# A change to a kernel

A Trainium2 kernel in raw Bass. Each change is traced through the code before it is run; then its result is given, and at the end why.

## The inputs

From the reference program:

~~~python
kernel_name = 'mk_cond_resid_d2_seqx_r4_4a8c89'
_drawn_inputs = setup_inputs
def setup_inputs(seed: int=0):
    np.random.seed(seed)
    _w = jnp.asarray
    def _rec_inputs():
        import jax
        import jax.numpy as jnp
        _rk = jax.random.key(seed)
        x = -7.109e-05 + 0.9999 * jax.random.normal(jax.random.fold_in(_rk, 1), (128, 64, 512), jnp.float32)
        _lenS = 64 - jax.random.randint(jax.random.fold_in(_rk, 7), (128,), 0, max(1, 64 // 4) + 1, jnp.int32)
        _lenS2 = 64 - jax.random.randint(jax.random.fold_in(_rk, 8), (128,), 0, max(1, 64 // 4) + 1, jnp.int32)
        itok_B_0_7 = jax.random.randint(jax.random.fold_in(_rk, 11), (128,), 0, 8, jnp.int32)
        itok_B_1_198 = jax.random.randint(jax.random.fold_in(_rk, 12), (128,), 1, 199, jnp.int32)
        return (x, itok_B_0_7, itok_B_1_198)
    x, itok_B_0_7, itok_B_1_198 = _rec_inputs()
    def _L0_cond_setup():
        import jax, jax.numpy as jnp
        import numpy as np
        B, C, D, T, N_SUBJECTS = (128, 64, 64, 512, 8)
        key = jax.random.key(seed)
        kx, ks, kw = jax.random.split(key, 3)
        x = jax.random.normal(kx, (B, C, T), dtype=jnp.float32)
        subjects = jax.random.randint(ks, (B,), 0, N_SUBJECTS, dtype=jnp.int64)
        weights = jax.random.normal(kw, (N_SUBJECTS, C, D), dtype=jnp.float32) * (1.0 / C ** 0.5)
        return {'x': x, 'subjects': subjects, 'weights': weights}
    _L0_cond_all = _L0_cond_setup()
    _L0_cond_in = {k: v for k, v in _L0_cond_all.items() if k in ('weights',)}
    del _L0_cond_all
    def _L1_cond_setup():
        import jax, jax.numpy as jnp
        import numpy as np
        B, C, T = (128, 64, 512)
        S, D = (200, 64)
        key = jax.random.key(seed)
        k1, k2, k3 = jax.random.split(key, 3)
        x = jax.random.normal(k1, (B, C, T), dtype=jnp.float32)
        conditions = jax.random.randint(k2, (B,), 0, S, dtype=jnp.int64)
        weights = jax.random.normal(k3, (S, C, D), dtype=jnp.float32) / jnp.sqrt(jnp.float32(C))
        return {'x': x, 'conditions': conditions, 'weights': weights}
    _L1_cond_all = _L1_cond_setup()
    _L1_cond_in = {k: v for k, v in _L1_cond_all.items() if k in ('weights',)}
    del _L1_cond_all
    return {'x': x, 'itok_B_0_7': itok_B_0_7, 'itok_B_1_198': itok_B_1_198, 'L0_cond_weights': _L0_cond_in['weights'], 'L1_cond_weights': _L1_cond_in['weights']}
def setup_inputs(seed=0):
    import zlib
    import numpy as np
    out = dict(_drawn_inputs(seed))
    spreads = {}
    factors = {}
    for name, (base, spread) in spreads.items():
        noise = np.random.default_rng([zlib.crc32(name.encode()), seed]).standard_normal(out[name].shape)
        drawn = base * np.exp(spread * noise) if base else spread * noise
        out[name] = jnp.asarray(drawn.astype(out[name].dtype))
    for name, factor in factors.items():
        out[name] = (out[name] * factor).astype(out[name].dtype)
    return out
~~~

## The kernel

This version passes the check below.

~~~python
import concourse.bass as bass
from concourse import mybir
from contextlib import ExitStack
def kernel_body(
    nc: bass.Bass,
    x_dram: bass.AP,
    subject_dram: bass.AP,
    cond_dram: bass.AP,
    w0_dram: bass.AP,
    w1_dram: bass.AP,
    out_dram: bass.AP,
):
    fp32 = mybir.dt.float32
    i32 = mybir.dt.int32
    ALU = mybir.AluOpType
    B, C, T = x_dram.shape
    S0 = w0_dram.shape[0]
    P = 2 * C
    J = 2
    Q = C // J
    SLOT = 4
    SLOTS = B // SLOT
    UNIT = 2 * SLOT
    UNITS = B // UNIT
    BANK = 512
    assert B == P and T == BANK and UNIT * C == BANK
    ROWS = S0 * C // P
    BLOCKS = [(0, 1), (1, 1)] + [(v, 2) for v in range(2, UNITS, 2)]
    M_COLUMNS = 4
    M_RING = 8
    M_BANKS = [6, 4] + [6] * 7
    Y_RING = 3
    TURN = 4
    TURNS = C // TURN
    W1_RING = 6
    EARLY = 2
    POOL = mybir.EngineType.Pool
    DVE = mybir.EngineType.DVE
    HALVES = [slice(0, C), slice(C, P)]
    QUARTERS = [slice(r * Q, (r + 1) * Q) for r in range(SLOT)]
    x_view = x_dram.rearrange("(s b) (p j) t -> (b p) s (j t)", b=SLOT, j=J)
    out_view = out_dram.rearrange("(s b) (q i) t -> (b q) s (i t)", b=SLOT, i=J)
    ctx = ExitStack()
    with ctx:
        def sb(name, shape, dt):
            return ctx.enter_context(nc.sbuf_tensor(name, shape, dt))
        def sem(name):
            return ctx.enter_context(nc.semaphore(name))
        xy = sb("xy", [P, SLOTS, J * T], fp32)
        w0_rows = sb("w0_rows", [P, ROWS, C], fp32)
        w0t = sb("w0t", [P, S0 * C], fp32)
        w1_rows = sb("w1_rows", [B, C, C], fp32)
        w1 = sb("w1", [P, UNITS * SLOT, C], fp32)
        w0b = sb("w0b", [P, UNITS * SLOT, C], fp32)
        m_diag = sb("m_diag", [P, 2, M_RING, J, P], fp32)
        ident = sb("ident", [P, P], fp32)
        mask = sb("mask", [P, 2], fp32)
        cond = sb("cond", [B, 1], i32)
        subjects = sb("subjects", [1, B], i32)
        psum = ctx.enter_context(nc.psum_tensor("psum", [P, 8, BANK], fp32))
        w0_psum = psum[0:C, 7, :]
        s_cond = sem("s_cond")
        s_subjects = sem("s_subjects")
        s_w0_rows = sem("s_w0_rows")
        s_gather = sem("s_gather")
        s_mask = sem("s_mask")
        s_zeros = sem("s_zeros")
        s_ident = sem("s_ident")
        s_w0_turned = sem("s_w0_turned")
        s_w0t = sem("s_w0t")
        s_w1_plus = sem("s_w1_plus")
        s_w1_turned = sem("s_w1_turned")
        s_w1_v = sem("s_w1_v")
        s_w1_s = sem("s_w1_s")
        s_w0b = sem("s_w0b")
        s_w0b_early = sem("s_w0b_early")
        s_m_psum = sem("s_m_psum")
        s_m_v = sem("s_m_v")
        s_m_s = sem("s_m_s")
        s_y_psum = sem("s_y_psum")
        s_y_v = sem("s_y_v")
        s_y_s = sem("s_y_s")
        s_x = [sem(f"s_x{n}") for n in range(UNITS)]
        s_out = [sem(f"s_out{n}") for n in range(UNITS)]
        block = ctx.enter_context(nc.Block())
        @block.sync
        def _(sp):
            def load(s, n):
                sp.dma_start(xy[:, s:s + n, :], x_view[:, s:s + n, :]).then_inc(s_x[s // 2], 16)
            sp.dma_start(cond[:, :], cond_dram.rearrange("(b o) -> b o", o=1)).then_inc(s_cond, 16)
            load(0, 2)
            load(2, 1)
            sp.wait_ge(s_w0b_early, EARLY * UNIT)
            load(3, 1)
            for v in range(2, UNITS):
                load(2 * v, 2)
            def store(s, n):
                sp.wait_ge(s_y_v, 2 * (s + n))
                sp.wait_ge(s_y_s, 2 * (s + n))
                sp.dma_start(out_view[:, s:s + n, :], xy[:, s:s + n, :]).then_inc(s_out[s // 2], 16)
            for v in range(UNITS - 1):
                store(2 * v, 2)
            store(SLOTS - 2, 1)
            store(SLOTS - 1, 1)
            for v in range(UNITS):
                sp.wait_ge(s_out[v], 32 if v == UNITS - 1 else 16)
        @block.gpsimd
        def _(pool):
            nc.gpsimd.memset(ident[:, :], 0.0).then_inc(s_zeros, 1)
            pool.wait_ge(s_zeros, 1)
            nc.gpsimd.affine_select(out=ident[:, :], in_=ident[:, :], compare_op=ALU.not_equal, fill=1.0,
                                    base=0, pattern=[[-1, P]], channel_multiplier=1).then_inc(s_ident, 1)
            pool.wait_ge(s_cond, 16)
            nc.gpsimd.indirect_dma_start(
                out=w1_rows[:, :, :].rearrange("b d e -> b (d e)"), out_offset=None,
                in_=w1_dram.rearrange("s d e -> s (d e)"),
                in_offset=bass.IndirectOffsetOnAxis(ap=cond[:, 0:1], axis=0)).then_inc(s_gather, 16)
            pool.wait_ge(s_subjects, 16)
            for first in range(EARLY * UNIT, B, 2 * UNIT):
                _, picked = nc.values_load_multi_w_load_instructions(
                    subjects[0:1, first:first + 2 * UNIT], engines=(POOL,), min_val=0, max_val=S0 - 1,
                    skip_runtime_bounds_check_because="subjects index the 8 matrices")
                if first == EARLY * UNIT:
                    pool.wait_ge(s_gather, 16)
                    pool.wait_ge(s_w0t, 4)
                for n in range(2 * UNIT):
                    v, odd, r = (first + n) // UNIT, n // SLOT % 2, n % SLOT
                    nc.gpsimd.tensor_copy(w0b[HALVES[odd], v * SLOT + r, :],
                                          w0t[HALVES[odd], bass.ds(picked[n] * C, C)]).then_inc(s_w0b, 1)
        @block.tensor
        def _(pe):
            pe.wait_ge(s_ident, 1)
            pe.wait_ge(s_w0_rows, 16)
            for z in range(ROWS):
                last = nc.tensor.transpose(w0_psum[:, z * P:(z + 1) * P], w0_rows[:, z, :], ident[:, :])
            last.then_inc(s_w0_turned, 1)
            pe.wait_ge(s_w1_plus, 1)
            for n in range(TURNS):
                if n >= W1_RING:
                    before = n - W1_RING
                    pe.wait_ge((s_w1_v, s_w1_s)[before % 2], 2 * (before // 2 + 1))
                for z in range(TURN):
                    last = nc.tensor.transpose(psum[0:C, n % W1_RING, z * B:(z + 1) * B],
                                               w1_rows[:, :, n * TURN + z], ident[:, :])
                last.then_inc(s_w1_turned, 1)
            def products(k):
                first, n = BLOCKS[k]
                if first + n <= EARLY:
                    pe.wait_ge(s_w0b_early, UNIT * (first + n))
                else:
                    pe.wait_ge(s_w0b, UNIT * (first + n - EARLY))
                if k >= 2:
                    pe.wait_ge(s_m_v, 2 * k)
                    pe.wait_ge(s_m_s, 2 * k)
                for v in range(first, first + n):
                    for j in range(J):
                        for r in range(SLOT):
                            for odd, rows in enumerate(HALVES):
                                at = (v % M_COLUMNS * J + j) * C
                                last = nc.tensor.matmul(psum[QUARTERS[r], M_BANKS[k] + odd, at:at + C],
                                                        w0b[rows, v * SLOT + r, j * Q:(j + 1) * Q],
                                                        w1[rows, v * SLOT + r, :], start=True, stop=True)
                last.then_inc(s_m_psum, 1)
            def apply(k):
                first, n = BLOCKS[k]
                pe.wait_ge(s_m_v, 2 * (k + 1))
                pe.wait_ge(s_m_s, 2 * (k + 1))
                for s in range(2 * first, 2 * (first + n)):
                    v, odd = s // 2, s % 2
                    pe.wait_ge(s_x[v], 32 if v == 1 else 16)
                    if s >= Y_RING:
                        pe.wait_ge(s_y_v, 2 * (s - Y_RING + 1))
                        pe.wait_ge(s_y_s, 2 * (s - Y_RING + 1))
                    for j in range(J):
                        for h, rows in enumerate(HALVES):
                            last = nc.tensor.matmul(psum[:, 2 * (s % Y_RING) + h, :],
                                                    m_diag[rows, odd, v % M_RING, j, :],
                                                    xy[rows, s, j * T:(j + 1) * T],
                                                    start=j == 0, stop=j == J - 1)
                    last.then_inc(s_y_psum, 1)
            pe.wait_ge(s_w1_v, TURNS)
            pe.wait_ge(s_w1_s, TURNS)
            products(0)
            for k in range(len(BLOCKS)):
                if k + 1 < len(BLOCKS):
                    products(k + 1)
                apply(k)
        def copy_w1(eng, copy, done, n):
            eng.wait_ge(s_w1_turned, n + 1)
            turned = psum[0:C, n % W1_RING, :].rearrange("q (k v o r) -> q o v r k", k=TURN, o=2, r=SLOT)
            for odd, rows in enumerate(HALVES):
                copy(w1[rows, :, n * TURN:(n + 1) * TURN].rearrange("q (v r) k -> q v r k", r=SLOT),
                     turned[:, odd, :, :, :]).then_inc(done, 1)
        def copy_m(eng, scale, done, odd, k):
            first, n = BLOCKS[k]
            eng.wait_ge(s_m_psum, k + 1)
            if first + n > M_RING:
                eng.wait_ge(s_y_psum, 2 * (first + n - M_RING))
            at = first % M_COLUMNS * J * C
            to = m_diag[:, odd, first % M_RING:first % M_RING + n, :, :].rearrange(
                "q v j (i b e) -> q b (v j) i e", i=J, b=2)
            for b in range(2):
                scale(to[:, b, :, :, :],
                      psum[:, M_BANKS[k] + odd, at:at + n * J * C].rearrange("q (w e i) -> q w i e", i=J, e=Q),
                      mask[:, b:b + 1]).then_inc(done, 1)
        def copy_y(eng, copy, done, i, s):
            eng.wait_ge(s_y_psum, s + 1)
            for h, rows in enumerate(HALVES):
                copy(xy[rows, s, i * T:(i + 1) * T], psum[HALVES[i], 2 * (s % Y_RING) + h, :]).then_inc(done, 1)
        def copies(eng, copy, scale, w1_done, m_done, y_done, odd):
            for n in range(odd, TURNS, 2):
                copy_w1(eng, copy, w1_done, n)
            eng.wait_ge(s_mask, 2 * SLOT)
            copy_m(eng, scale, m_done, odd, 0)
            copy_m(eng, scale, m_done, odd, 1)
            for k, (first, n) in enumerate(BLOCKS):
                for s in range(2 * first, 2 * (first + n)):
                    copy_y(eng, copy, y_done, odd, s)
                if k + 2 < len(BLOCKS):
                    copy_m(eng, scale, m_done, odd, k + 2)
        @block.vector
        def _(dve):
            for r, rows in enumerate(QUARTERS):
                for b in range(2):
                    nc.vector.memset(mask[rows, b:b + 1], 1.0 if b == r % 2 else 0.0).then_inc(s_mask, 1)
            dve.wait_ge(s_ident, 1)
            dve.wait_ge(s_subjects, 16)
            dve.wait_ge(s_w0_turned, 1)
            turned = w0_psum.rearrange("q (y j s k) -> q j s k y", y=J, j=J, s=S0)
            one = ident[0:C, 0:C].rearrange("q (o k y j) -> q j o k y", o=1, y=J, j=J)
            for rows in HALVES:
                for j in range(J):
                    nc.vector.tensor_tensor(
                        w0t[rows, :].rearrange("q (s j k y) -> q j s k y", s=S0, j=J, y=J)[:, j, :, :, :],
                        turned[:, j, :, :, :],
                        one[:, j, :, :, :].to_broadcast((C, S0, Q // J, J)), ALU.add).then_inc(s_w0t, 1)
            _, picked = nc.values_load_multi_w_load_instructions(
                subjects[0:1, 0:EARLY * UNIT], engines=(DVE,), min_val=0, max_val=S0 - 1,
                skip_runtime_bounds_check_because="subjects index the 8 matrices")
            dve.wait_ge(s_w0t, 4)
            for n in range(EARLY * UNIT):
                v, odd, r = n // UNIT, n // SLOT % 2, n % SLOT
                nc.vector.tensor_copy(w0b[HALVES[odd], v * SLOT + r, :],
                                      w0t[HALVES[odd], bass.ds(picked[n] * C, C)]).then_inc(s_w0b_early, 1)
            dve.wait_ge(s_gather, 16)
            diagonal = w1_rows[:, :, :].rearrange("b d e -> b (d e)")[:, ::C + 1]
            nc.vector.tensor_scalar_add(diagonal, diagonal, 1.0).then_inc(s_w1_plus, 1)
            copies(dve, nc.vector.tensor_copy, nc.vector.tensor_scalar_mul, s_w1_v, s_m_v, s_y_v, 0)
        @block.scalar
        def _(act):
            act.dma_start(w0_rows[:, :, :], w0_dram.rearrange("s (k j) d -> (s k) j d", j=ROWS)
                          ).then_inc(s_w0_rows, 16)
            act.dma_start(subjects[:, :], subject_dram.rearrange("(o b) -> o b", o=1)).then_inc(s_subjects, 16)
            copies(act, nc.scalar.copy, nc.scalar.mul, s_w1_s, s_m_s, s_y_s, 1)
_INS = ['x', 'itok_B_0_7', 'itok_B_1_198', 'L0_cond_weights', 'L1_cond_weights']
_OUTS = [((128, 64, 512), 'float32')]
def kernel(**inputs):
    import numpy as _np
    import concourse.bacc as _bacc
    from concourse import mybir as _mybir
    from concourse.bass_utils import run_bass_kernel_spmd as _run
    nc = _bacc.Bacc("TRN2", target_bir_lowering=False, num_devices=1)
    arrays, args = {}, []
    for name in _INS:
        a = _np.ascontiguousarray(inputs[name])
        arrays[f"in_{name}_dram"] = a
        args.append(nc.dram_tensor(f"in_{name}_dram", a.shape, _mybir.dt.from_np(a.dtype), kind="ExternalInput").ap())
    for i, (shape, dtype) in enumerate(_OUTS):
        dt = _mybir.dt.from_np(_np.dtype(dtype))
        args.append(nc.dram_tensor(f"out_{i}_dram", shape, dt, kind="ExternalOutput").ap())
    kernel_body(nc, *args)
    r = _run(nc, [arrays], core_ids=[0])
    got = tuple(r.results[0][f"out_{i}_dram"] for i in range(len(_OUTS)))
    return got[0]
~~~

## The check

Each version is built for the chip and then run in the instruction-level simulator with its race detector on. The run must end, and the outputs must be finite and agree with the reference within bounds. A version can fail by a data race, a semaphore race, a deadlock, NaN or inf, wrong values, a read of memory that it has not written, or a refusal by the build. The simulator fills memory that was never written with NaN and refuses most reads of bytes that still belong to an earlier tile.

## Change 1, to the kernel above

~~~diff
--- before.py
+++ after.py
@@ -26,6 +26,7 @@
     assert B == P and T == BANK and UNIT * C == BANK
     ROWS = S0 * C // P
     BLOCKS = [(0, 1), (1, 1)] + [(v, 2) for v in range(2, UNITS, 2)]
+    NARROW = [4, 6]
     M_COLUMNS = 4
     M_RING = 8
     M_BANKS = [6, 4] + [6] * 7
@@ -34,11 +35,14 @@
     TURNS = C // TURN
     W1_RING = 6
     EARLY = 2
+    WARM = 34
+    WARM_PARTS = [(1, 6), (5, 4), (9, 4), (12, 3), (15, 2)]
     POOL = mybir.EngineType.Pool
     DVE = mybir.EngineType.DVE
     HALVES = [slice(0, C), slice(C, P)]
     QUARTERS = [slice(r * Q, (r + 1) * Q) for r in range(SLOT)]
     x_view = x_dram.rearrange("(s b) (p j) t -> (b p) s (j t)", b=SLOT, j=J)
+    narrow_view = out_dram.rearrange("(p h) c t -> (h c) p t", h=2)
     out_view = out_dram.rearrange("(s b) (q i) t -> (b q) s (i t)", b=SLOT, i=J)
     ctx = ExitStack()
     with ctx:
@@ -98,8 +102,18 @@
                 sp.wait_ge(s_y_v, 2 * (s + n))
                 sp.wait_ge(s_y_s, 2 * (s + n))
                 sp.dma_start(out_view[:, s:s + n, :], xy[:, s:s + n, :]).then_inc(s_out[s // 2], 16)
-            for v in range(UNITS - 1):
-                store(2 * v, 2)
+            def store_narrow(v):
+                sp.wait_ge(s_y_v, 4 * (v + 1))
+                sp.wait_ge(s_y_s, 4 * (v + 1))
+                sp.dma_start(narrow_view[:, SLOT * v:SLOT * (v + 1), :],
+                             xy[:, 2 * v:2 * v + 2, :].rearrange("q s (a t) -> q (s a) t", a=2)
+                             ).then_inc(s_out[v], 16)
+            for k, (first, n) in enumerate(BLOCKS):
+                for v in range(first, min(first + n, UNITS - 1)):
+                    if k in NARROW:
+                        store_narrow(v)
+                    else:
+                        store(2 * v, 2)
             store(SLOTS - 2, 1)
             store(SLOTS - 1, 1)
             for v in range(UNITS):
@@ -134,6 +148,13 @@
             for z in range(ROWS):
                 last = nc.tensor.transpose(w0_psum[:, z * P:(z + 1) * P], w0_rows[:, z, :], ident[:, :])
             last.then_inc(s_w0_turned, 1)
+            def warm(n):
+                for z in range(n):
+                    nc.tensor.transpose(psum[0:C, z % W1_RING, 0:P], w0_rows[:, z % ROWS, :], ident[:, :])
+            warm(WARM)
+            for parts, n in WARM_PARTS:
+                pe.wait_ge(s_gather, parts)
+                warm(n)
             pe.wait_ge(s_w1_plus, 1)
             for n in range(TURNS):
                 if n >= W1_RING:
@@ -178,19 +199,48 @@
                                                     xy[rows, s, j * T:(j + 1) * T],
                                                     start=j == 0, stop=j == J - 1)
                     last.then_inc(s_y_psum, 1)
+            def apply_narrow(k):
+                first, n = BLOCKS[k]
+                pe.wait_ge(s_m_v, 2 * (k + 1))
+                pe.wait_ge(s_m_s, 2 * (k + 1))
+                for s in range(2 * first, 2 * (first + n)):
+                    v, a = s // 2, s % 2
+                    pe.wait_ge(s_x[v], 16)
+                    pe.wait_ge(s_y_v, 2 * (s - Y_RING + 1))
+                    pe.wait_ge(s_y_s, 2 * (s - Y_RING + 1))
+                    for j in range(J):
+                        for h in range(2):
+                            r = 2 * a + h
+                            for odd, columns in enumerate(HALVES):
+                                last = nc.tensor.matmul(psum[columns, 2 * (s % Y_RING) + h, :],
+                                                        m_diag[QUARTERS[r], odd, v % M_RING, j, 0:C],
+                                                        xy[QUARTERS[r], 2 * v + odd, j * T:(j + 1) * T],
+                                                        start=j == 0, stop=j == J - 1)
+                    last.then_inc(s_y_psum, 1)
             pe.wait_ge(s_w1_v, TURNS)
             pe.wait_ge(s_w1_s, TURNS)
             products(0)
             for k in range(len(BLOCKS)):
                 if k + 1 < len(BLOCKS):
                     products(k + 1)
-                apply(k)
+                if k in NARROW:
+                    apply_narrow(k)
+                else:
+                    apply(k)
         def copy_w1(eng, copy, done, n):
             eng.wait_ge(s_w1_turned, n + 1)
             turned = psum[0:C, n % W1_RING, :].rearrange("q (k v o r) -> q o v r k", k=TURN, o=2, r=SLOT)
             for odd, rows in enumerate(HALVES):
                 copy(w1[rows, :, n * TURN:(n + 1) * TURN].rearrange("q (v r) k -> q v r k", r=SLOT),
                      turned[:, odd, :, :, :]).then_inc(done, 1)
+        def copy_m_narrow(eng, copy, done, odd, k):
+            first, n = BLOCKS[k]
+            eng.wait_ge(s_m_psum, k + 1)
+            eng.wait_ge(s_y_psum, 2 * (first + n - M_RING))
+            at = first % M_COLUMNS * J * C
+            copy(m_diag[:, odd, first % M_RING:first % M_RING + n, :, 0:C],
+                 psum[:, M_BANKS[k] + odd, at:at + n * J * C].rearrange("q (v j e) -> q v j e", v=n, j=J)
+                 ).then_inc(done, 2)
         def copy_m(eng, scale, done, odd, k):
             first, n = BLOCKS[k]
             eng.wait_ge(s_m_psum, k + 1)
@@ -207,6 +257,14 @@
             eng.wait_ge(s_y_psum, s + 1)
             for h, rows in enumerate(HALVES):
                 copy(xy[rows, s, i * T:(i + 1) * T], psum[HALVES[i], 2 * (s % Y_RING) + h, :]).then_inc(done, 1)
+        def copy_y_narrow(eng, copy, done, odd, s):
+            v, a = s // 2, s % 2
+            eng.wait_ge(s_y_psum, s + 1)
+            for h, rows in enumerate(HALVES):
+                if a == 0 and h == 1:
+                    eng.wait_ge(s_y_psum, s + 2)
+                copy(xy[rows, 2 * v + odd, a * T:(a + 1) * T],
+                     psum[HALVES[odd], 2 * (s % Y_RING) + h, :]).then_inc(done, 1)
         def copies(eng, copy, scale, w1_done, m_done, y_done, odd):
             for n in range(odd, TURNS, 2):
                 copy_w1(eng, copy, w1_done, n)
@@ -215,8 +273,13 @@
             copy_m(eng, scale, m_done, odd, 1)
             for k, (first, n) in enumerate(BLOCKS):
                 for s in range(2 * first, 2 * (first + n)):
-                    copy_y(eng, copy, y_done, odd, s)
-                if k + 2 < len(BLOCKS):
+                    if k in NARROW:
+                        copy_y_narrow(eng, copy, y_done, odd, s)
+                    else:
+                        copy_y(eng, copy, y_done, odd, s)
+                if k + 2 in NARROW:
+                    copy_m_narrow(eng, copy, m_done, odd, k + 2)
+                elif k + 2 < len(BLOCKS):
                     copy_m(eng, scale, m_done, odd, k + 2)
         @block.vector
         def _(dve):
~~~

### Trace

1. Hunks in order.
 - `NARROW = [4, 6]` picks blocks (6,2) and (10,2), that is units 6, 7, 10 and 11.
 - `WARM` and `WARM_PARTS` are counts. `narrow_view` is a second view of `out_dram`.
 - SP: the store loop now runs over `BLOCKS`, and `store_narrow` uses `s_y_v`, `s_y_s` and `s_out[v]`.
 - PE: `warm` transposes `w0_rows` into PSUM banks 0 to 5, with waits on `s_gather` at 1, 5, 9, 12 and 15. `apply_narrow` uses 32-row operands and Y banks 0 to 5.
 - DVE and ACT: `copy_m_narrow` does one copy with `then_inc(done, 2)`. `copy_y_narrow` adds a wait for `s + 2`. `copies` dispatches.

2. Warm-up. ROWS = 8*64/128 = 4, so `w0_rows[:, z % ROWS, :]` is [128,64] and its transpose is [64,128], which fits `psum[0:C, z % W1_RING, 0:P]`. Are the inputs written? `pe.wait_ge(s_ident, 1)` and `pe.wait_ge(s_w0_rows, 16)` stand above. Does DVE collide? It reads `w0_psum`, bank 7, while the warm-up touches only 0 to 5. The later turn transposes into banks 0 to 5 are on PE too. The Trainium skill states that matmuls start and complete in program order, so they overwrite the warm data. Each turn covers 4*128 = 512 columns before `last.then_inc(s_w1_turned, 1)`, so no reader sees warm contents.

3. Partial waits. `pe.wait_ge(s_gather, 1)` up to 15 precede a DMA total of 16. Does any data depend on them? The transposes after them read `w0_rows` and `ident` only, and `w1_rows` is read after `pe.wait_ge(s_w1_plus, 1)`, which DVE raises after `dve.wait_ge(s_gather, 16)`. Only one DMA increments `s_gather`, and nothing clears it. Each threshold is at most 16, so the waits end whether the count climbs by ones or jumps. The Trainium skill's DMA page says an intermediate value does not tell which bytes have landed; nothing here relies on which. A residual doubt is whether the checker objects to a wait that is not a multiple of 16; the printed code does not decide it.

4. M copy, k = 4. `eng.wait_ge(s_y_psum, 2 * (8 - 8))` is a wait for 0, satisfied at once. Slots 6 and 7 have no earlier user. `at` = 6%4*128 = 256, and 256 + 2*2*64 = 512, the bank's end. The source is "q (v j e)" of shape [128,2,2,64], and the destination `m_diag[:, odd, 6:8, :, 0:C]` has the same shape. For k = 6 the wait is 2*(12-8) = 8; slots 2 and 3 were used by units 2 and 3, whose last turn is s = 7, giving count 8. The slots close. Block 8 later refills slots 6 and 7 through `copy_m` after 16, which is the end of unit 7.

5. Counts on `s_m_v`. A wide block gives two increments of 1; a narrow block gives one of 2 on its only copy. `pe.wait_ge(s_m_v, 2 * (k + 1))` for k = 4 asks 10: four wide blocks give 8, plus 2. `products(5)` asks 10 as well before overwriting banks 6 and 7. No threshold is reached early, because the single copy covers all 256 columns. The Trainium skill's overview lists compute semaphore increments as 1; a value of 2 on one instruction is therefore an open build risk, with no refusal visible in the code.

6. Meaning of M. `products` puts sample r's 32 rows at `QUARTERS[r]` with 64 columns in natural channel order. The wide path splits that order as "(w e i)"; the narrow path keeps it. Thus the stationary operand `m_diag[QUARTERS[r], odd, v % M_RING, j, 0:C]` is [32,64], the moving operand `xy[QUARTERS[r], 2 * v + odd, j*T...]` is [32,512], and the output is [64,512] on `HALVES[odd]`. Contraction over p for j = 0 and 1 sums all 64 channels. The values agree without a mask.

7. Array legality and banks. The operands both start at 32r; the tensor engine page allows 0/32/64/96, with the output at 0 or 64. Could two row tiles write one bank together? Bank 2*(s%3)+h pairs with only r = 2a+h inside a turn, and both `odd` outputs share that row tile. The next user of the bank is s+3, which waits for `2 * (s - Y_RING + 1)` on both engines. For accumulation, `start=j == 0` clears bank × quadrants; `odd` 0 and 1 occupy different quadrants, so neither clears the other before j = 1.

8. Overwriting x in place is the sharpest place. Take unit 6: s = 12 (a = 0) reads quarters 0 and 1 of slots 12 and 13; s = 13 (a = 1) reads quarters 2 and 3 of the same slots. The copy at s = 12, h = 0 writes rows 0..63 after count 13: the readers of those rows were all in turn 12. The copy at h = 1 writes rows 64..127, which turn 13 still reads; `eng.wait_ge(s_y_psum, s + 2)` asks 14, after turn 13. At s = 13 both halves follow count 14. DVE writes slot 12 and ACT slot 13, so they are disjoint. The wait closes the hazard.

9. Does that extra wait deadlock? PE turn 13 needs `s_y_v` ≥ 2*(13-2) = 22, the copies through s = 10. On neither engine do those stand behind the new wait, so turn 13 proceeds. Turn 15 asks 26, the copies of s = 12, which finish after 14. For PE between blocks, `products(5)` precedes `apply_narrow(4)` and needs block 4's M, copied after y of block 2. At the other end, `products(7)` needs block 6's M, copied after y of block 4, whose `apply_narrow(4)` is already issued. No cycle forms.

10. Copy and PSUM readers. DVE reads `HALVES[0]` and ACT `HALVES[1]`: different quadrants of a bank. While they read turn s, PE writes in the Y banks only s+1 or s+2, whose banks differ modulo 3.

11. Stores. Turn (v,a) places sample 8v+4*odd+2a+h at partition 64h+c, slot 2v+odd, half a. `narrow_view` index p = 4v+2*odd+a with "(p h)" gives sample 2p+h, the same number; "(s a)" gives 2*odd+a. (h c) merges with stride T. `store_narrow(6)` waits for 28 = 2*14 increments on each engine, the end of turn 13. The loop gives v = 0..14 once each, `min(14 + 2, 15)` stopping the last block; the two single stores finish unit 15. `s_out` totals match 16 and 32.

12. x arrival: narrow units have v ≥ 2, loaded by `load(2 * v, 2)`, so `pe.wait_ge(s_x[v], 16)` covers both slots.

13. Weighing: no memory, value or progress fault is found. The riskiest access is the h = 1 copy over rows still needed by turn a = 1, closed by `eng.wait_ge(s_y_psum, s + 2)`. The doubts left are the partial DMA counts and the increment of 2. The forecast is a pass.

Verdict before the run: it passes the check (chance of passing: 80 in 100).

### Result

The version failed with a semaphore race.

~~~text
SemaphoreRace: PE (I-1322) waits for semaphore $103 s_gather >= 1, which can be met part-way through Pool (I-148) (incremented it to 16): on hardware the wait may pass before all of it has landed.
~~~

## Trying a fix

The message sets the PE wait `s_gather >= 1` against the one Pool instruction that takes `s_gather` to 16, the indirect gather. A DMA's 16 increments come from engines that finish independently, so 1 is met part-way through. Change 1 brought this in with `pe.wait_ge(s_gather, parts)`; its thresholds 5, 9, 12 and 15 have the same slip. Trace step 3 showed that no data rests on them, but left open whether the check objects. The pacing needs a semaphore raised in ordered single steps. `s_w0b_early` supplies 16 of them from DVE copies just before DVE's own gather wait, and `products(0)` already waits for its partial count 8. Waiting for 16 five times would lose the steps. The other printed DMA waits ask for full totals.

~~~diff
--- before.py
+++ after.py
@@ -154,5 +154,5 @@
             warm(WARM)
             for parts, n in WARM_PARTS:
-                pe.wait_ge(s_gather, parts)
+                pe.wait_ge(s_w0b_early, parts)
                 warm(n)
             pe.wait_ge(s_w1_plus, 1)
~~~

Each later increment of `s_w0b_early` follows the counted ones on DVE, so the partial thresholds are sound; 15 lies below the total of 16. DVE needs `s_w0_turned`, which PE raises before `warm`, so no cycle forms. `w1_rows` stays guarded by `s_w1_plus`. The remaining risk is a fault hidden behind the first, such as the increment of 2 in `copy_m_narrow` or an access in the narrow path; its even thresholds and waits recount correctly. Chance of passing: 88 in 100.

The patched version passed the check.

The pass confirms that the report is gone and that the check finds no second fault behind it; the patched version was not run on a chip. The patch cures the fault: all five warm-up waits now count ordered DVE copies. It gives up the tie to the gather's progress, so the last transposes may end before the gather lands.

## Why change 1 failed

The DMA page that step 3 cites asks for multiples of 16. A partial count is sound when the uncounted increments come after the counted ones or after the wait. Before the change PE had no wait on `s_gather`; its reads of `w1_rows` stood behind `s_w1_plus`, which follows DVE's full wait.

On a chip no wrong data follows from these lines: the transposes read `w0_rows` and `ident`, and the turns overwrite banks 0 to 5.

The trace in hindsight. Step 3 reached the right line and stopped short of the fault, with a sentence that is true but answers only the question of a hang: "Each threshold is at most 16, so the waits end whether the count climbs by ones or jumps." It tested for a hang and for dependent data, both soundly, but not for the check's own class, a semaphore race, which concerns the wait itself. Its error is to leave the doubt at "the printed code does not decide it". One `.then_inc(s_gather, 16)` against thresholds below 16, read with the DMA page's rule and the check's list, which names a semaphore race, was enough to expect the report.

Step 13 kept the doubt but ranked it under a pass. The doubt in step 5 about `.then_inc(done, 2)` was unfounded as far as this check goes: the patched version keeps that line and passed. The narrow path of steps 4 and 6 to 12 also stands unaltered there, which settles nothing for a chip.

To carry over. Where several DMAs or engine instructions raise one semaphore, ask of each increment that the wait does not count whether it is ordered after the wait or after the counted ones.
